# A change to a kernel

A Trainium2 kernel in raw Bass. Each change is traced through the code before it is run; then its result is given, and at the end why.

## The inputs

The reference program's inputs, by name, type and shape:

~~~text
x: float32 [3125, 256]
src: int32 [50000]
dst: int32 [50000]
edge_attr_16: float32 [50000, 16]
edge_type_3: int32 [50000]
node_type_6: int32 [3125]
L0_gnn_Wk: float32 [6, 256, 256]
L0_gnn_bk: float32 [6, 256]
L0_gnn_Wq: float32 [6, 256, 256]
L0_gnn_bq: float32 [6, 256]
L0_gnn_Wv: float32 [6, 256, 256]
L0_gnn_bv: float32 [6, 256]
L0_gnn_relation_pri: float32 [3, 8]
L0_gnn_Wa: float32 [3, 32, 32]
L0_gnn_Wm: float32 [3, 32, 32]
L0_gnn_ln_g: float32 [256]
L0_gnn_ln_b: float32 [256]
L0_mix_Wqkv: float32 [768, 256]
L0_mix_ln1_g: float32 [256]
L0_mix_ln1_b: float32 [256]
L0_mix_W1: float32 [256, 256]
L0_mix_b1: float32 [256]
L0_mix_W2: float32 [256, 256]
L0_mix_b2: float32 [256]
L0_mix_ln2_g: float32 [256]
L0_mix_ln2_b: float32 [256]
L0_ffn_attention_mask: float32 [8, 1, 1, 128]
L0_ffn_wr: float32 [256, 1]
L0_ffn_br: float32 [1]
L0_ffn_w1: float32 [256, 1024]
L0_ffn_b1: float32 [1024]
L0_ffn_w2: float32 [1024, 256]
L0_ffn_b2: float32 [256]
~~~

## The kernel

This version passes the check below. Parts that the changes do not touch are left out, as marked.

~~~python
from contextlib import ExitStack
import numpy as np
import concourse.bass as bass
import concourse.mybir as mybir
F32 = mybir.dt.float32
I32 = mybir.dt.int32
BF16 = mybir.dt.bfloat16
ALU = mybir.AluOpType
ACT = mybir.ActivationFunctionType
AX = mybir.AxisListType.X
ds = bass.ds
P = 128
N, D = 3125, 256
C = D // P
H, DK = 8, 32
NTY, ETY = 6, 3
TH = ETY * H
NT = -(-N // P)
NP = NT * P
LAST = N - (NT - 1) * P
# ... lines 21 to 25 left out
ET = NB * BT
NG = ET // EG
NHG = 2 * NG
# ... lines 29 to 32 left out
WN = 21
KW = WN * ETY
NPASS = -(-N // (2 * WN))
ERAW = -(-ET // P)
UN, CG = 6, 3
# ... lines 38 to 41 left out
SELECT_STEPS = 1 + C + 1 + 4
NU = -(-NG // UN)
# ... lines 44 to 53 stand in the diff
KSEL = max(1, int(0.5 * N)) - 1
EPS_LN, EPS_ATTN = 1e-5, 1e-6
BIG = -3.0e38
EMPTY = -1.0e30
BITS, ROUNDS = 4, 8
GT, NQ, COUNT_AT = 2, 2, 28
# ... lines 60 to 62 left out
def build(nc, a, out):
# ... lines 64 to 67 left out
    xn_d = scratch("xn_scratch", (NP, D))
    mix_d = scratch("mix_scratch", (NP, D))
    agg_d = scratch("agg_scratch", (AR, D))
# ... lines 71 to 74 left out
    with ExitStack() as ctx:
# ... lines 76 to 82 left out
            def take(self, *shape):
                n = int(np.prod(shape))
                v = self.t[:, self.at:self.at + n]
                self.at += n
                assert self.at <= self.size, self.at
                if len(shape) == 2:
                    return v.rearrange("p (a b) -> p a b", b=shape[1])
                if len(shape) == 3:
                    return v.rearrange("p (a b c) -> p a b c", b=shape[1], c=shape[2])
                if len(shape) == 4:
                    return v.rearrange("p (a b c d) -> p a b c d", b=shape[1], c=shape[2], d=shape[3])
                return v
        ident = sb("ident", [P, P])
        identb = sb("identb", [P, P], BF16)
        ones = sb("ones", [P, P])
# ... lines 98 to 101 left out
        vecs = {n: sb("v_" + n, [P, D]) for n in vec_names}
# ... lines 103 to 122 left out
        bad = sb("bad", [P, 2])
# ... lines 124 to 127 left out
        tail_i = sb("tail_i", [P, 2], I32)
        node_i3 = sb("node_i3", [P, NT], I32)
        step_f = sb("step_f", [P, NHG])
        big = Arena("big", NG * C * 2 * KW + RING_BIG * EG * 2 * D)
# ... lines 132 to 145 left out
        base0 = big.take(NHG)
# ... lines 147 to 267 left out
        node_f, last_f, cnt_f, is_head, no_row = (edge.take(NT) for _ in range(5))
        last_i, cnt_i = (edge.take(NT).bitcast(I32) for _ in range(2))
        junk = edge.take(NHG)
# ... lines 271 to 273 left out
        fw2 = big.take(FJ, D)
        stg = [big.take(C, ETY, UN * RW) for _ in range(2)]
        keep = big.take(2, UN // CG, D)
# ... lines 277 to 284 stand in the diff
        cols_c = big.take(C, NP)
        ga, xn = big.take(GR, D), big.take(GR, D)
# ... lines 287 to 295 stand in the diff
        flip_i, top_i, digit_i, theta_i = (big.take(1).bitcast(I32) for _ in range(4))
        reach = big.take(15, NT)
# ... lines 298 to 302 left out
        psum = ctx.enter_context(nc.psum_tensor("ps", [P, 8 * 512], F32))
        ps = [psum[:, i * 512:(i + 1) * 512] for i in range(8)]
        hslot = [psum[:, i * 1024:(i + 1) * 1024] for i in range(2)]
        stage_sems, stage_no, settled = [], [0], [None]
        def sem(name):
            stage_sems.append(nc.alloc_semaphore(name=f"s{stage_no[0]}_{name}"))
            return stage_sems[-1]
# ... lines 310 to 338 left out
        class Chain:
# ... lines 340 to 347 left out
            def due(self):
                self.eng.wait_ge(self.s, self.base + self.n)
# ... lines 350 to 353 left out
        def at_least(eng, event, count):
            if count > 0:
                eng.wait_ge(event, count)
# ... lines 357 to 388 left out
        xn_done, T_ps, cols_done, k_ps, min_done, exp_done, kf_done, acc_done = (
            sem(n) for n in ("xn", "xT_ps", "cols", "k_ps", "kmin", "kexp", "kf", "acc"))
# ... lines 391 to 405 left out
        with nc.Block() as block:
            @block.sync
            def _(sp):
# ... lines 409 to 420 left out
                sp.dma_start(rows[0:LAST, NT - 1, :], x_d[(NT - 1) * P:N, :]).then_inc(s_x, 16)
                full, per = (ERAW - 1) * P * P, ERAW - 1
                rest = (E - full) // P
                tail = E - full - rest * P
                for j, name in enumerate(("src", "dst", "edge_type_3")):
# ... lines 426 to 430 left out
                    sp.dma_start(raw[rest:rest + 1, j, per, 0:tail],
                                 flat_d[full + rest * P:E].rearrange("(r c) -> r c", r=1)).then_inc(s_edges, 16)
# ... lines 433 to 462 left out
                for t in range(ETY):
                    sp.dma_start(q_d[N:NP, t * D:(t + 1) * D], rows[LAST:P, NT - 1, :]).then_inc(s_padst, 16)
# ... lines 465 to 492 left out
            def _(pool):
# ... lines 494 to 502 left out
                c(pool.affine_select(out=ident[:, :], in_=ident[:, :], compare_op=ALU.not_equal, fill=1.0, base=0,
                                     pattern=[[-1, P]], channel_multiplier=1))
                c(pool.memset(tri, 1.0))
                c(pool.affine_select(out=tri, in_=tri, compare_op=ALU.is_ge, fill=0.0, base=-1,
                                     pattern=[[1, P]], channel_multiplier=-1))
# ... lines 508 to 515 left out
                c(pool.affine_select(out=valid[:, :], in_=valid[:, :], compare_op=ALU.is_ge, fill=0.0, base=E - 1,
                                     pattern=[[-P, ET]], channel_multiplier=-1))
                c(pool.memset(hmask, 1.0))
                for v, pat in ((hmask[:, 0:P].rearrange("p (g m) -> p g m", m=DK), [[-DK, 4], [0, DK]]),
                               (hmask[:, P:P + 4], [[-DK, 4]])):
                    c(pool.affine_select(out=v, in_=v, compare_op=ALU.is_ge, fill=0.0, base=0, pattern=pat,
                                         channel_multiplier=1))
                    c(pool.affine_select(out=v, in_=v, compare_op=ALU.is_ge, fill=0.0, base=DK - 1,
                                         pattern=[[-q[0], q[1]] for q in pat], channel_multiplier=-1))
# ... lines 525 to 527 left out
                def inverse_deviations(part):
                    first, end = PARTS[part], PARTS[part + 1]
                    pool.wait_ge(s_var, part + 1)
# ... lines 531 to 563 left out
                def store_kv(t):
# ... lines 565 to 567 left out
                    pool.indirect_dma_start(kv_d[:, :], where(t), tab_kv[:, t.k, :], None).then_inc(g_kvout[t.k], 16)
                def store_q(t):
# ... lines 570 to 572 left out
                    pool.indirect_dma_start(q_d[:, :], where(t), tab_q[:, t.k, :], None).then_inc(g_qout[t.k], 16)
# ... lines 574 to 581 left out
                def gained(t):
                    if t is None:
                        return
                    if t.t == 0:
                        pool.wait_ge(s_pri, 1)
                    seen(pool, m_xh, t)
                    seen(pool, m_c, t.at(-3))
                    pool.tensor_tensor(x1g[:, t.t % 3, :], xh[:, t.k, :], vecs["L0_mix_ln1_g"][:, :], ALU.mult).then_inc(m_xg, 1)
# ... lines 590 to 601 left out
            def _(act):
                def normalise(t):
# ... lines 604 to 607 left out
                    act.activation(rows[:, t, :], rows[:, t, :], ACT.Identity, bias=nmr_all[:, t:t + 1],
                                   scale=rstd_all[:, t:t + 1]).then_inc(xn_done, 1)
# ... lines 610 to 614 left out
                def front(t):
# ... lines 616 to 618 left out
                    act.activation(cols[:, :, t * P:(t + 1) * P], chunks(ps[t % 2][:, 0:D]), ACT.Copy).then_inc(cols_done, 1)
                front(0)
                for t in range(NT):
# ... lines 622 to 624 left out
                    act.activation(kmin[:, t % 2, :], ps[2 + t % 2][:, 0:D], ACT.Relu, scale=-1.0).then_inc(min_done, 1)
# ... lines 626 to 669 left out
                def centre(t):
# ... lines 671 to 675 left out
                    act.activation(xh[:, t.k, :], tx[:, t.k, :], ACT.Identity, bias=nmr[:, t.k:t.k + 1],
                                   scale=rss[:, t.k, 0:1]).then_inc(m_xh, 1)
                def elu(t):
# ... lines 679 to 682 left out
                    act.activation(qmin[:, t.k, :], ps[2][:, 0:D], ACT.Relu, scale=-1.0).then_inc(m_min, 1)
                    seen(act, m_kf, t.at(-2))
                    seen(act, m_min, t)
                    act.activation(qexp[:, t.k, :], qmin[:, t.k, :], ACT.Exp, scale=-1.0).then_inc(m_exp, 1)
# ... lines 687 to 714 left out
            def _(pe):
# ... lines 716 to 721 left out
                pe.matmul(ps[7][:, 256:256 + NTY * NT], ones[:, :], marked, start=True, stop=True).then_inc(s_tysum, 1)
# ... lines 723 to 748 left out
                for t in range(NT):
# ... lines 750 to 782 left out
                    if t == NT - 3:
                        pe.wait_ge(s_bad, 1)
                        pe.wait_ge(s_keys, 3)
                        pe.matmul(ps[7][:, 0:1], ones[:, :], bad[:, 0:1], start=True, stop=True).then_inc(s_badall, 1)
# ... lines 787 to 911 left out
            def _(dve):
# ... lines 913 to 923 left out
                v3 = "p (y t) -> p y t"
# ... lines 925 to 939 left out
                def front(part):
                    dve.wait_ge(s_rstd, part + 1)
                    for t in range(PARTS[part], PARTS[part + 1]):
                        dve.tensor_scalar(rows[:, t, :], rows[:, t, :], mv_all[:, t, 0:1], rstd_all[:, t:t + 1],
                                          ALU.subtract, ALU.mult).then_inc(xn_done, 1)
# ... lines 945 to 993 left out
                def distances():
                    c(dve.tensor_tensor(halves(rel), halves(dstf[:, :]),
                                        base0.rearrange("p (g k) -> p g k", k=1).to_broadcast([P, NHG, 2]), ALU.subtract))
                    c(dve.memset(next0, -BIG))
                    c(dve.tensor_tensor(next0[:, 0:NHG - 1], base0[:, 1:NHG], base0[:, 0:NHG - 1], ALU.subtract))
                def beyond():
                    c(dve.tensor_tensor(halves(past), halves(rel),
                                        next0.rearrange("p (g k) -> p g k", k=1).to_broadcast([P, NHG, 2]), ALU.is_gt))
                    c(dve.tensor_tensor(past, past, valid[:, :], ALU.mult))
                def outside():
# ... lines 1004 to 1009 stand in the diff
                    c(dve.tensor_scalar(pad_f, pad_f, float(NP + P), None, ALU.add))
# ... lines 1011 to 1013 left out
                    c(dve.scalar_tensor_tensor(slot_f, ps[4][:, 0:NS], float(P), slot_f, ALU.mult, ALU.add))
                    c(dve.tensor_tensor(slot_f, slot_f, empty_f, ALU.add))
                    c(dve.tensor_scalar(to_i, slot_f, float(-P), None, ALU.add))
# ... lines 1017 to 1021 left out
                    c(dve.tensor_tensor(vecs["L0_mix_ln2_b"][:, :], vecs["L0_mix_ln2_b"][:, :], vecs["L0_gnn_ln_b"][:, :],
                                        ALU.add))
# ... lines 1024 to 1166 left out
                    cm(dve.scalar_tensor_tensor(x2m[:, t.k, :], x2m[:, t.k, :], mvs[:, 2 + t.k, 0:1], vecs["L0_mix_ln2_g"][:, :],
                                                ALU.subtract, ALU.mult))
                    seen(dve, m_xin, t, 16)
                    cm(dve.tensor_tensor(xr[:, t.k, :], xr[:, t.k, :], vecs["L0_mix_ln2_b"][:, :], ALU.add))
# ... lines 1171 to 1188 left out
            ab, oh, oc, qd, pr, sc, ms, yd, ye, ud, ue = (sem(n) for n in (
# ... lines 1190 to 1259 left out
            def _(pool):
                def rows_of(g):
                    s = g % RING
                    at_least(pool, yd, g - RING + 1)
                    for k in range(EG):
# ... lines 1265 to 1271 stand in the diff
                rows_of(1)
                pool.wait_ge(s_end, 2)
                pool.iota(iota_mi, pattern=[[1, 64]], base=0, channel_multiplier=0).then_inc(s_ni, 1)
# ... lines 1275 to 1281 left out
                for ch in range(C):
                    v = selT[:, ch, :, :].rearrange("p t (g d) -> p t g d", d=DK)
                    c(pool.affine_select(out=v, in_=v, compare_op=ALU.not_equal, fill=1.0, base=-4 * ch,
                                         pattern=[[-H, ETY], [-1, 4], [0, DK]], channel_multiplier=1))
                c(pool.memset(sel96, 0.0))
                for q in range(4):
                    c(pool.affine_select(out=sel96, in_=sel96, compare_op=ALU.not_equal, fill=1.0, base=-TH * q,
                                         pattern=[[-1, TH]], channel_multiplier=1))
                assert c.n == SELECT_STEPS
                n = passes_of(pool)
                with pool.If(n > 1):
                    pool.wait_ge(fb_a, 1)
                    pool.iota(base_i[:, :], pattern=[[WN, NHG]], base=0, channel_multiplier=0)
                    pool.iota(fb_acc.bitcast(I32).rearrange("p a b -> p (a b)")[:, 0:KW + 1], pattern=[[1, KW + 1]], base=0,
                              channel_multiplier=0).then_inc(fb_v3, 1)
                    with pool.Fori(0, NB) as b:
# ... lines 1298 to 1304 left out
                        for k in range(BT):
                            pool.indirect_dma_start(kv[:, k // EG, k % EG, :], None, kv_d[0:N, :],
                                                    bass.IndirectOffsetOnAxis(ap=fb_idx[:, k:k + 1], axis=0)
                                                    ).then_inc(fb_b, 16)
# ... lines 1309 to 1315 stand in the diff
                def distances(g):
                    if not in_range(g):
# ... lines 1318 to 1320 left out
                    at_least(act, oh, g)
# ... lines 1322 to 1324 left out
                    act.activation(ohT[:, g % 2, :], dist, ACT.Relu, bias=ones[:, 0:1], scale=-1.0).then_inc(oh, 1)
                def onehots(g):
# ... lines 1327 to 1339 left out
                    act.activation(oneh[:, g % RING, :, :].rearrange("p k m -> p (k m)"), gap.rearrange("p a m -> p (a m)"),
                                   ACT.Relu, bias=ones[:, 0:1], scale=-1.0).then_inc(oc, 1)
# ... lines 1342 to 1348 left out
                def keep_rows(g):
# ... lines 1350 to 1355 left out
                    act.activation(rows_of_sums(g), sums_of(g), ACT.Copy).then_inc(ye, 1)
                def keep_sums(g):
# ... lines 1358 to 1360 left out
                    act.activation(ustore[:, g, :, :].rearrange("p c (g k) -> p c g k", g=2),
                                   sums_of(g).rearrange("p (c g k) -> p c g k", c=C, g=2)[:, :, :, 0:KW], ACT.Copy
                                   ).then_inc(ue, 1)
# ... lines 1364 to 1386 left out
                def spread_factors(k, ch):
                    act.wait_ge(mB, NB + C * (k - 1) + ch + 1)
                    act.activation(fsp[:, ch, :, :].rearrange("p t (b u) -> p (t b) u", u=2),
                                   fac_ps[ch].rearrange("p (a u) -> p a u", u=1).to_broadcast([P, ETY * NB, 2]),
                                   ACT.Copy).then_inc(s_zk, 1)
# ... lines 1392 to 1395 left out
                act.activation(zsb[0:4 * TH, :], z_ps, ACT.Copy).then_inc(s_zk, 1)
# ... lines 1397 to 1420 left out
            def _(pe):
# ... lines 1422 to 1471 left out
                def spread_maxima(b):
# ... lines 1473 to 1475 left out
                    at_least(pe, sbt, b)
                    pe.matmul(mB_ps, mall[0:TH, b:b + 1].to_broadcast([TH, P]), ident[0:TH, 0:TH],
                              start=True, stop=True).then_inc(mB, 1)
                def turn_bases(k):
                    pe.wait_ge(s_ed, 1 + k)
# ... lines 1481 to 1487 stand in the diff
                for b in range(-1, NB - 1):
                    if b == SEARCH_AT - 2:
# ... lines 1490 to 1531 left out
                with pe.If(n > 1):
# ... lines 1533 to 1538 left out
                    pe.matmul(ps[1][0:TH, 160:161], fb_m, ones[:, 0:1], start=True, stop=True).then_inc(fb_o, 1)
# ... lines 1540 to 1554 left out
            def _(dve):
# ... lines 1556 to 1595 left out
                def subtract(b):
# ... lines 1597 to 1653 left out
                def node_rows(chain, part):
                    if part == 0:
# ... lines 1656 to 1658 left out
                        chain(dve.tensor_copy(cnt_f, cnt_i))
                        chain(dve.tensor_copy(last_f, last_i))
                    elif part == 1:
                        chain(dve.tensor_tensor(last_f, node_f, last_f, ALU.subtract))
                        chain(dve.tensor_scalar(is_head, last_f, 0.0, None, ALU.is_equal))
                        chain(dve.tensor_scalar(no_row, cnt_f, 0.0, None, ALU.is_equal))
# ... lines 1665 to 1678 stand in the diff
                    elif step == 2:
                        tail_rows(chain)
# ... lines 1681 to 1734 left out
                with dve.If(n > 1):
                    dve.wait_ge(s_zk, 1 + C)
                    dve.wait_ge(ue, NG)
# ... lines 1738 to 1762 left out
                    dve.tensor_tensor(fb_s3, fb_s3, mB_ps.rearrange("p (e j) -> p e j", e=1).to_broadcast([P, ET, TH]),
                                      ALU.subtract).then_inc(fb_f1, 1)
# ... lines 1765 to 1821 left out
            s_zrow, s_zst = sem("zero_row"), sem("zero_row_stored")
            sc_first, sc_second, ck_ps, ck_kept = (sem(n) for n in (
                "scaled_first", "scaled_second", "rows_ps", "rows_kept"))
# ... lines 1825 to 1830 stand in the diff
                "xf", "row", "gate"))
            x3_T, x3_Tc, h_ps, hd, y_in, y_ok, out_ok, out_st = (sem(n) for n in (
                "xf_turned", "xf_copied", "h_ps", "h", "y_ps", "y", "out", "out_stored"))
            s_const3, s_cnt, s_tot, s_eq, s_eqsum, vsel = (sem(n) for n in (
                "select_constants", "counted", "counts_summed", "equals_marked", "equals_summed", "select_step"))
# ... lines 1836 to 1840 left out
            def chunks_through(k):
                return min(NCK, (k + 1) * (UN // CG))
            def scale(eng, k, ch):
                n, g0 = unit_groups(k), k * UN
                return eng.tensor_tensor(stg[k % 2][:, ch, :, 0:n * RW].rearrange("p t (g m) -> p t g m", g=n),
                                         ustore[:, g0:g0 + n, ch, :].rearrange("p g (m t) -> p t g m", t=ETY),
                                         fsp[:, ch, :, g0:g0 + n].rearrange("p t (g m) -> p t g m", m=1)
                                         .to_broadcast([P, ETY, n, RW]), ALU.mult)
# ... lines 1849 to 1868 left out
            def _(sp):
                sp.wait_ge(s_fresh, 1)
                sp.wait_ge(s_zrow, 1)
                sp.wait_ge(ue, NG)
                def load_part(i):
                    if i < len(MIX_PARTS):
                        t, n = MIX_PARTS[i]
                        sp.dma_start(rows[:, t:t + n, :], mix_d[t * P:(t + n) * P, :].rearrange("(t p) d -> p t d", p=P)
                                     ).then_inc(mix_in, 16)
                    elif i < len(MIX_PARTS) + C:
                        ch = i - len(MIX_PARTS)
                        sp.dma_start(fw1[:, ch, :], a["L0_ffn_w1"][ch * P:(ch + 1) * P, :]).then_inc(s_fw, 16)
                    elif i < len(MIX_PARTS) + C + 2:
                        j = (i - len(MIX_PARTS) - C) * FS
# ... lines 1883 to 1921 stand in the diff
                for t in range(NT):
                    n = P if t < NT - 1 else LAST
                    sp.wait_ge(out_ok, t + 1)
                    sp.dma_start(out[t * P:t * P + n, :], rows[0:n, t, :]).then_inc(out_st, 16)
                sp.wait_ge(out_st, 16 * NT)
            @block.gpsimd
            def _(pool):
                c = Chain(pool, pc)
                pool.wait_ge(s_fresh, 1)
                pool.wait_ge(s_zst, 16)
# ... lines 1932 to 1960 stand in the diff
                    if not 0 <= t < NT:
                        return
                    pool.wait_ge(ready, t + 1)
# ... lines 1964 to 1984 stand in the diff
            def _(act):
                act.wait_ge(s_fresh, 1)
                for ck in range(NCK):
                    k, n = ck // (UN // CG), chunk_groups(ck) * RW
# ... lines 1989 to 1996 stand in the diff
                def puts(first, last):
                    for t in range(first, last):
                        put(t)
                    return max(first, last)
                def gelu(p, q):
                    w = nodes_in(p)
                    at_least(act, y_in, period(p - 1)[0] if p else 0)
# ... lines 2004 to 2010 left out
                for p in range(NPER + 1):
                    if p == 1:
                        n = puts(n, turned(y_slot(0)))
                    if p < NPER:
# ... lines 2015 to 2025 stand in the diff
                    if ck < 3:
                        pe.wait_ge(ue, NG - 2 + ck)
                    at_least(pe, ck_kept, ck - 3)
                    for ch, scaled in enumerate((sc_first, sc_second)):
                        pe.wait_ge(scaled, k + 1)
                        for t in range(ETY):
# ... lines 2032 to 2050 stand in the diff
                    ins.then_inc(x3_T, 1)
                def turns(first, last):
# ... lines 2053 to 2055 left out
                def up(p, q):
# ... lines 2057 to 2060 left out
                    for j in range(FS):
                        f = q * FS + j
                        for ch in range(C):
                            ins = pe.matmul(hslot[q % 2][:, j * GT * P:j * GT * P + w], fw1[:, ch, f * P:(f + 1) * P],
                                            cols[:, ch, at:at + w], start=(ch == 0), stop=(ch == C - 1))
                    ins.then_inc(h_ps, 1)
                def down(t):
# ... lines 2068 to 2073 stand in the diff
                                        start=(f == 0), stop=(f == FJ - 1))
                    ins.then_inc(y_in, 1)
                def count(slot):
                    r = slot - COUNT_AT
                    if 0 <= r < ROUNDS:
                        pe.wait_ge(x3_Tc, NT)
                        pe.wait_ge(s_cnt, r + 1)
                        pe.matmul(ps[7][:, 0:15], ones[:, :], counts, start=True, stop=True).then_inc(s_tot, 1)
                    elif r == ROUNDS:
                        pe.wait_ge(s_eq, 1)
                        pe.matmul(ps[7][:, 0:2 * NT], ones[:, :], marks.rearrange("p a t -> p (a t)"), start=True, stop=True)
# ... lines 2085 to 2092 stand in the diff
                        for q in range(NQ):
                            up(p, q)
# ... lines 2095 to 2102 left out
            def _(dve):
                c = Chain(dve, vc)
# ... lines 2105 to 2118 stand in the diff
                                      chunks(vecs["L0_ffn_b2"][:, :]), ALU.add).then_inc(y_ok, 1)
                def with_mix_input(i):
                    k = i % GR
                    dve.wait_ge(ga_in[k], 16 * (i // GR + 1))
                    dve.wait_ge(xn_in[k], 16 * (i // GR + 1))
                    dve.tensor_tensor(ga[:, k, :], ga[:, k, :], xn[:, k, :], ALU.add).then_inc(ad, 1)
                def gnn_stats(i):
                    dve.wait_ge(ad, i + 1)
                    dve.bn_stats(sm3[:, i % 3, :], ga[:, i % GR, :]).then_inc(st3, 1)
                def gnn_var(i):
                    dve.wait_ge(st3, i + 1)
                    at_least(dve, r3, 2 * (i - 2))
                    dve.bn_aggr(mv3[:, i % 3, :], sm3[:, i % 3, :]).then_inc(v3, 1)
                def gained(i):
                    dve.wait_ge(v3, i + 1)
                    at_least(dve, rwd, i - 2)
                    dve.scalar_tensor_tensor(gb[:, i % 3, :], ga[:, i % GR, :], mv3[:, i % 3, 0:1], vecs["L0_gnn_ln_g"][:, :],
                                             ALU.subtract, ALU.mult).then_inc(g1, 1)
                def with_rows(i):
                    dve.wait_ge(r3, 2 * i + 2)
# ... lines 2139 to 2144 left out
                def ffn_var(i):
                    dve.wait_ge(st4, i + 1)
                    at_least(dve, r4, 2 * (i - 2))
                    dve.bn_aggr(mv4[:, i % 3, :], sm4[:, i % 3, :]).then_inc(v4, 1)
                def normed(i):
                    dve.wait_ge(r4, 2 * i + 2)
                    dve.wait_ge(v4, i + 1)
                    at_least(dve, x3_T, i - XR + 1)
                    at_least(dve, gt, i - XR + 1)
                    dve.tensor_scalar(x3[:, i % XR, :], gb[:, i % 3, :], mv4[:, i % 3, 0:1], rs4[:, i % 3, 0:1], ALU.subtract,
                                      ALU.mult).then_inc(x3d, 1)
# ... lines 2156 to 2158 left out
                def gate(i):
                    at_least(dve, gt, i)
                    dve.tensor_tensor_reduce(xo2, x3[:, i % XR, :], wr[:, :], 1.0, 0.0, ALU.mult, ALU.add,
                                             w_all[:, i:i + 1]).then_inc(gt, 1)
                def stats_of(i):
                    with_mix_input(i)
# ... lines 2165 to 2178 stand in the diff
                    ffn_stats(1)
                    with_rows(2)
# ... lines 2181 to 2187 left out
                def normalise_pair(a):
# ... lines 2189 to 2200 left out
                    ffn_var(b)
                    row_so_far(a - 1)
# ... lines 2203 to 2208 stand in the diff
                for i in range(3, NT, 2):
                    normalise_pair(i)
# ... lines 2211 to 2217 left out
                dve.wait_ge(s_const3, 1)
# ... lines 2219 to 2313 left out
~~~

## The check

Each version is built for the chip and then run in the instruction-level simulator with its race detector on. The run must end, and the outputs must be finite and agree with the reference within bounds. A version can fail by a data race, a semaphore race, a deadlock, NaN or inf, wrong values, a read of memory that it has not written, or a refusal by the build. The simulator fills memory that was never written with NaN and refuses most reads of bytes that still belong to an earlier tile.

## Change 1, to the kernel above

~~~diff
--- before.py
+++ after.py
@@ -44,10 +44,17 @@
 NCK = -(-NG // CG)
 RW = 2 * WN
 CR = CG * RW
-HW = NHG // 2
-HALF_AT = 8
-T_AT = 1 + NG * RW
-AR = T_AT + NHG
+HALF_AT = 5
+H_OF = (2 * (HALF_AT + 1) * UN, NHG - 2 * (HALF_AT + 1) * UN)
+H_AT = (0, H_OF[0])
+HW = max(H_OF)
+EARLY = 5
+EARLY_AT = HALF_AT + 3
+STATS_AT = 13
+T_AT = 1
+W_AT = T_AT + NHG
+W_HALF = W_AT + H_OF[0] * WN
+AR = W_AT + NHG * WN
 GR, XR = 8, 6
 F = 4 * D
 FJ = F // P
@@ -277,8 +284,8 @@
         fsp = big.take(C, ETY, NG)
         FSP_FREE = max(g for g in range(NG) if g % RING == (big.at - 1 - kv_at) // (EG * 2 * D)) + 1
         zrow = big.take(D)
-        same_h = [vecs[name][0:NHG // 2, 0:NHG] for name in ("L0_mix_ln1_g", "L0_mix_ln1_b")]
-        same_t = [vecs[name][0:NHG // 2, 0:NHG] for name in ("L0_mix_ln2_g", "L0_mix_ln2_b")]
+        same_h = [vecs[name][0:HW, 0:NHG] for name in ("L0_mix_ln1_g", "L0_mix_ln1_b")]
+        same_t = [vecs[name][0:HW, 0:NHG] for name in ("L0_mix_ln2_g", "L0_mix_ln2_b")]
         base_f = vecs["L0_mix_b2"][:, 0:NHG + 1]
         heads, tails, total = wqT, w1T, w2T
         big.reset()
@@ -287,9 +294,9 @@
         gb = big.take(3, D)
         x3 = big.take(XR, D)
         xo2 = big.take(D)
-        fh = big.take(2, FJ, GT * P)
         sm3, mv3, rs3 = big.take(3, 6), big.take(3, 2), big.take(3, 2)
         sm4, mv4, rs4 = big.take(3, 6), big.take(3, 2), big.take(3, 2)
+        fh = big.take(2, FJ, GT * P)
         tri3 = big.take(P)
         limit, room = big.take(1), big.take(1)
         digits_i, cand_i, bits_i = (big.take(15).bitcast(I32) for _ in range(3))
@@ -1004,6 +1011,8 @@
                     c(dve.tensor_tensor(rel, valid[:, :], inw, ALU.subtract))
                     c(dve.tensor_tensor(rel, rel, past, ALU.max))
                     c(dve.tensor_reduce(bad[:, 0:1], rel, AX, ALU.max))
+                    c(dve.scalar_tensor_tensor(bad[:, 0:1], base0[:, H_OF[0]:H_OF[0] + 1], float(EARLY * P), bad[:, 0:1],
+                                               ALU.is_lt, ALU.max))
                     dve.sem_inc(s_bad, 1)
                 def slots():
                     c(dve.tensor_scalar(pad_f, slot_j, float(P), iota_p[:, 0:1], ALU.mult, ALU.add))
@@ -1265,7 +1274,7 @@
                         e = EG * g + k
                         pool.indirect_dma_start(kv_slots[s][:, k, :], None, kv_d[0:N, :],
                                                 bass.IndirectOffsetOnAxis(ap=src_i[:, e:e + 1], axis=0)).then_inc(got[s], 16)
-                pool.iota(tail_i[:, :], pattern=[[HW * WN, 2]], base=1, channel_multiplier=WN)
+                pool.iota(tail_i[:, :], pattern=[[H_AT[1] * WN, 2]], base=W_AT, channel_multiplier=WN)
                 pool.iota(node_i3[:, :], pattern=[[P, NT]], base=0, channel_multiplier=1)
                 pool.wait_ge(s_end, 1)
                 rows_of(0)
@@ -1309,7 +1318,7 @@
                             pool.indirect_dma_start(fb_q[:, k, :], None, q_rows[0:N * ETY, :],
                                                     bass.IndirectOffsetOnAxis(ap=fb_idq[:, k:k + 1], axis=0)
                                                     ).then_inc(fb_b, 16)
-                    pool.iota(tail_i[:, :], pattern=[[HW * WN, 2]], base=1, channel_multiplier=WN)
+                    pool.iota(tail_i[:, :], pattern=[[H_AT[1] * WN, 2]], base=W_AT, channel_multiplier=WN)
                     pool.iota(node_i3[:, :], pattern=[[P, NT]], base=0, channel_multiplier=1).then_inc(fb_v3, 1)
             @block.scalar
             def _(act):
@@ -1481,7 +1490,7 @@
                     for part in range(2):
                         for o in range(2):
                             ins = pe.matmul(ps[0][0:HW, 2 * o + part:2 * o + part + 1],
-                                            base_f[0:1, part * HW + o:part * HW + o + HW], ones[0:1, 0:1], start=True, stop=True)
+                                            base_f[0:1, H_AT[part] + o:H_AT[part] + o + HW], ones[0:1, 0:1], start=True, stop=True)
                     ins.then_inc(s_baseT, 1)
                 pe.wait_ge(s_end, 2)
                 pe.wait_ge(s_ed, 1)
@@ -1665,14 +1674,14 @@
                         chain(dve.scalar_tensor_tensor(no_row, last_f, float(WN), no_row, ALU.is_ge, ALU.max))
                     elif part == 2:
                         chain(dve.scalar_tensor_tensor(last_f, cnt_f, float(WN), last_f, ALU.mult, ALU.add))
-                        chain(dve.scalar_tensor_tensor(cnt_f, cnt_f, float(T_AT + WN - 2), last_f, ALU.add, ALU.subtract))
+                        chain(dve.scalar_tensor_tensor(cnt_f, cnt_f, float(T_AT + WN - W_AT - 1), last_f, ALU.add, ALU.subtract))
                         chain(dve.tensor_tensor(cnt_f, cnt_f, is_head, ALU.mult))
                         chain(dve.tensor_tensor(last_f, last_f, cnt_f, ALU.add))
                     else:
-                        chain(dve.tensor_scalar(cnt_f, last_f, -1.0, float(WN - 1), ALU.mult, ALU.add))
+                        chain(dve.tensor_scalar(cnt_f, last_f, -1.0, float(WN - W_AT), ALU.mult, ALU.add))
                         chain(dve.tensor_tensor(cnt_f, cnt_f, no_row, ALU.mult))
                         chain(dve.tensor_tensor(last_f, last_f, cnt_f, ALU.add))
-                        chain(dve.tensor_scalar(node_i3[:, :], last_f, float(1 - WN), None, ALU.add))
+                        chain(dve.tensor_scalar(node_i3[:, :], last_f, float(W_AT - WN), None, ALU.add))
                 def search(chain, step, k):
                     if step in (0, 1):
                         shared_nodes(chain, step, k)
@@ -1825,6 +1834,7 @@
             ck_st, mix_in = pair("rows_stored"), sem("mix_in")
             s_fw, s_head, s_tails = sem("ffn_weights_in"), pair("heads_in"), pair("tails_in")
             s_total, s_totalk, s_totalst = pair("totals_ps"), pair("totals_kept"), sem("totals_stored")
+            s_earlyst = sem("early_totals_stored")
             ga_in, xn_in = ([sem(f"{n}{k}") for k in range(GR)] for n in ("agg_in", "xn_in"))
             ad, st3, v3, r3, g1, gs, st4, v4, r4, x3d, rwd, gt = (sem(n) for n in (
                 "with_xn", "gnn_stats", "gnn_var", "gnn_rstd", "gained", "summed", "ffn_stats", "ffn_var", "ffn_rstd",
@@ -1883,39 +1893,48 @@
                         sp.dma_start(fw2[:, j:j + FS, :], a["L0_ffn_w2"][j * P:(j + FS) * P, :].rearrange("(j p) d -> p j d", p=P)
                                      ).then_inc(s_fw, 16)
                 def load_heads(part):
-                    sp.dma_start(heads[0:HW, part, :],
-                                 agg_d[1 + part * HW * WN:1 + (part + 1) * HW * WN, :].rearrange("(p s) d -> p s d", s=WN)[:, 0, :]
+                    at = W_AT + H_AT[part] * WN
+                    sp.dma_start(heads[0:H_OF[part], part, :],
+                                 agg_d[at:at + H_OF[part] * WN, :].rearrange("(p s) d -> p s d", s=WN)[:, 0, :]
                                  ).then_inc(s_head[part], 16)
+                def store_totals(m, stored):
+                    sp.dma_start(agg_d[T_AT + H_AT[m]:T_AT + H_AT[m] + H_OF[m], :], total[0:H_OF[m], m, :]).then_inc(stored, 16)
+                def load_xn(t):
+                    at_least(sp, ad, t - GR + 1)
+                    sp.dma_start(xn[:, t % GR, :], xn_d[t * P:(t + 1) * P, :]).then_inc(xn_in[t % GR], 16)
                 sp.dma_start(agg_d[0:1, :], zrow[0:1, :]).then_inc(s_zst, 16)
                 load_part(0)
+                load_part(1)
                 for k in range(NU):
                     sp.wait_ge(ck_kept, chunks_through(k))
                     ck0 = k * (UN // CG)
                     full = sum(1 for ck in range(ck0, chunks_through(k)) if chunk_groups(ck) == CG)
                     if full:
-                        sp.dma_start(agg_d[1 + ck0 * CR:1 + (ck0 + full) * CR, :].rearrange("(c p) d -> p c d", p=CR),
+                        sp.dma_start(agg_d[W_AT + ck0 * CR:W_AT + (ck0 + full) * CR, :].rearrange("(c p) d -> p c d", p=CR),
                                      keep[0:CR, k % 2, 0:full, :]).then_inc(ck_st[k % 2], 16)
                     else:
                         n = chunk_groups(ck0) * RW
-                        sp.dma_start(agg_d[1 + ck0 * CR:1 + ck0 * CR + n, :], keep[0:n, k % 2, 0, :]).then_inc(ck_st[k % 2], 16)
-                    load_part(k + 1)
-                    if k == HALF_AT + 2:
+                        sp.dma_start(agg_d[W_AT + ck0 * CR:W_AT + ck0 * CR + n, :], keep[0:n, k % 2, 0, :]).then_inc(ck_st[k % 2], 16)
+                    if k == HALF_AT + 1:
                         for i in range(2):
                             sp.wait_ge(ck_st[i], 16 * ((HALF_AT + 2 - i) // 2))
                         load_heads(0)
+                    load_part(k + 2)
+                    if k == EARLY_AT:
+                        sp.wait_ge(s_totalk[0], 1)
+                        store_totals(0, s_earlyst)
+                        sp.wait_ge(sc_first, EARLY_AT)
+                        sp.wait_ge(sc_second, EARLY_AT)
+                        for t in range(GR):
+                            load_xn(t)
                 for i in range(2):
                     sp.wait_ge(ck_st[i], 16 * ((NU + 1 - i) // 2))
                 load_heads(1)
-                def load_xn(t):
-                    at_least(sp, ad, t - GR + 1)
-                    sp.dma_start(xn[:, t % GR, :], xn_d[t * P:(t + 1) * P, :]).then_inc(xn_in[t % GR], 16)
-                sp.wait_ge(sc_first, NU)
-                sp.wait_ge(sc_second, NU)
-                for t in range(GR):
-                    load_xn(t)
+                for t in range(EARLY):
+                    sp.wait_ge(ga_in[t], 16)
                 for m in range(2):
-                    sp.wait_ge(s_totalk[m], 1)
-                    sp.dma_start(agg_d[T_AT + m * HW:T_AT + (m + 1) * HW, :], total[0:HW, m, :]).then_inc(s_totalst, 16)
+                    sp.wait_ge(s_totalk[m], 2 - m)
+                    store_totals(m, s_totalst)
                 sp.wait_ge(s_totalst, 32)
                 for t in range(GR, NT):
                     load_xn(t)
@@ -1932,29 +1951,26 @@
                 for i in range(2):
                     pool.wait_ge(ck_st[i], 16 * ((HALF_AT + 2 - i) // 2))
                 def load_tails(part):
-                    pool.indirect_dma_start(tails[0:HW, part, :], None, agg_d[0:1 + (T_AT - 1 if part else (HALF_AT + 1) * UN * RW), :],
-                                            bass.IndirectOffsetOnAxis(ap=tail_i[0:HW, part:part + 1], axis=0)
+                    pool.indirect_dma_start(tails[0:H_OF[part], part, :], None, agg_d[0:AR if part else W_HALF, :],
+                                            bass.IndirectOffsetOnAxis(ap=tail_i[0:H_OF[part], part:part + 1], axis=0)
                                             ).then_inc(s_tails[part], 16)
-                load_tails(0)
-                pool.wait_ge(sc_first, NU)
-                pool.wait_ge(sc_second, NU)
-                pool.iota(digits_i, pattern=[[1, 15]], base=1, channel_multiplier=0)
-                pool.memset(flip_i, -1)
-                pool.memset(top_i, -2 ** 31)
-                c(pool.memset(limit, -BIG))
-                c(pool.memset(tri3, 1.0))
-                c(pool.affine_select(out=tri3, in_=tri3, compare_op=ALU.is_ge, fill=0.0, base=-1,
-                                     pattern=[[1, P]], channel_multiplier=-1))
-                pool.affine_select(out=limit, in_=limit, compare_op=ALU.is_ge, fill=BIG, base=LAST - 1,
-                                   pattern=[[0, 1]], channel_multiplier=-1).then_inc(s_const3, 1)
-                for i in range(2):
-                    pool.wait_ge(ck_st[i], 16 * ((NU + 1 - i) // 2))
-                load_tails(1)
+                def select_constants():
+                    pool.wait_ge(sc_first, NU)
+                    pool.wait_ge(sc_second, NU)
+                    pool.iota(digits_i, pattern=[[1, 15]], base=1, channel_multiplier=0)
+                    pool.memset(flip_i, -1)
+                    pool.memset(top_i, -2 ** 31)
+                    c(pool.memset(limit, -BIG))
+                    c(pool.memset(tri3, 1.0))
+                    c(pool.affine_select(out=tri3, in_=tri3, compare_op=ALU.is_ge, fill=0.0, base=-1,
+                                         pattern=[[1, P]], channel_multiplier=-1))
+                    pool.affine_select(out=limit, in_=limit, compare_op=ALU.is_ge, fill=BIG, base=LAST - 1,
+                                       pattern=[[0, 1]], channel_multiplier=-1).then_inc(s_const3, 1)
                 def gather(t):
                     if t >= NT:
                         return
                     at_least(pool, g1, t - GR + 1)
-                    pool.indirect_dma_start(ga[:, t % GR, :], None, agg_d[0:AR, :],
+                    pool.indirect_dma_start(ga[:, t % GR, :], None, agg_d[0:W_HALF if t < EARLY else AR, :],
                                             bass.IndirectOffsetOnAxis(ap=node_i3[:, t:t + 1], axis=0)
                                             ).then_inc(ga_in[t % GR], 16)
                 def root(t, ready, mv, rs, done):
@@ -1964,21 +1980,31 @@
                     pool.tensor_scalar(rs[:, t % 3, 1:2], mv[:, t % 3, 1:2], EPS_LN, None, ALU.add).then_inc(done, 1)
                     pool.wait_ge(done, 2 * t + 1)
                     pool.tensor_tensor(rs[:, t % 3, 0:1], rs[:, t % 3, 1:2], nhalf[:, 0:1], ALU.pow).then_inc(done, 1)
-                pool.wait_ge(s_totalst, 32)
-                for t in range(3):
+                load_tails(0)
+                pool.wait_ge(sc_first, EARLY_AT)
+                pool.wait_ge(sc_second, EARLY_AT)
+                pool.wait_ge(s_earlyst, 16)
+                for t in range(EARLY):
                     gather(t)
                 root(0, v3, mv3, rs3, r3)
+                root(0, v4, mv4, rs4, r4)
                 root(1, v3, mv3, rs3, r3)
-                root(0, v4, mv4, rs4, r4)
-                gather(3)
-                gather(4)
                 root(2, v3, mv3, rs3, r3)
-                for t in range(1, NT, 2):
-                    if t > 1:
-                        root(t, v3, mv3, rs3, r3)
-                        root(t + 1, v3, mv3, rs3, r3)
+                for i in range(2):
+                    pool.wait_ge(ck_st[i], 16 * ((NU + 1 - i) // 2))
+                load_tails(1)
+                root(1, v4, mv4, rs4, r4)
+                root(2, v4, mv4, rs4, r4)
+                select_constants()
+                for t in range(3, NT, 2):
+                    root(t, v3, mv3, rs3, r3)
+                    root(t + 1, v3, mv3, rs3, r3)
                     root(t, v4, mv4, rs4, r4)
                     root(t + 1, v4, mv4, rs4, r4)
+                    if t == 3:
+                        pool.wait_ge(s_totalst, 32)
+                        gather(5)
+                        gather(6)
                     gather(t + 4)
                     gather(t + 5)
             @block.scalar
@@ -1989,8 +2015,14 @@
                     act.wait_ge(ck_ps, ck + 1)
                     at_least(act, ck_st[k % 2], 16 * (k // 2))
                     act.activation(keep[0:n, k % 2, ck % (UN // CG), :], ps[4 + ck % 4][0:n, 0:D], ACT.Copy).then_inc(ck_kept, 1)
-                act.wait_ge(s_total[0], 1)
-                act.activation(total[0:HW, 0, :], ps[0][0:HW, 0:D], ACT.Copy).then_inc(s_totalk[0], 1)
+                    if ck == chunks_through(EARLY_AT) - 1:
+                        act.wait_ge(s_total[0], 1)
+                        act.activation(total[0:H_OF[0], 0, :], ps[0][0:H_OF[0], 0:D], ACT.Copy).then_inc(s_totalk[0], 1)
+                def keep_totals():
+                    act.wait_ge(s_earlyst, 16)
+                    for m in range(2):
+                        act.wait_ge(s_total[m], 2 - m)
+                        act.activation(total[0:H_OF[m], m, :], ps[5][0:H_OF[m], m * D:(m + 1) * D], ACT.Copy).then_inc(s_totalk[m], 1)
                 def put(t):
                     act.wait_ge(x3_T, t + 1)
                     act.activation(cols[:, :, t * P:(t + 1) * P], chunks(ps[6 + t % 2][:, 0:D]), ACT.Copy).then_inc(x3_Tc, 1)
@@ -2015,11 +2047,21 @@
                         for q in range(NQ):
                             gelu(p, q)
                             n = puts(n, turned(up_slot(p, q)))
+                    if p == 0:
+                        keep_totals()
                     if p > 1:
                         for t in period(p - 1):
                             n = puts(n, turned(y_slot(t)))
             @block.tensor
             def _(pe):
+                def total_of(to, m, parts):
+                    n, at = H_OF[m], H_AT[m]
+                    for part in range(parts):
+                        pe.matmul(to[0:n, :], same_h[part][0:H_OF[part], at:at + n], heads[0:H_OF[part], part, :],
+                                  start=(part == 0), stop=False)
+                        ins = pe.matmul(to[0:n, :], same_t[part][0:H_OF[part], at:at + n], tails[0:H_OF[part], part, :],
+                                        start=False, stop=(part == parts - 1))
+                    return ins
                 pe.wait_ge(s_fresh, 1)
                 for ck in range(NCK):
                     k, n, at = ck // (UN // CG), chunk_groups(ck) * RW, ck % (UN // CG) * CR
@@ -2032,19 +2074,19 @@
                             ins = pe.matmul(ps[4 + ck % 4][0:n, ch * P:(ch + 1) * P], stg[k % 2][:, ch, t, at:at + n],
                                             bd_m[:, t, :], start=(t == 0), stop=(t == ETY - 1))
                     ins.then_inc(ck_ps, 1)
-                for part in range(2):
-                    pe.wait_ge(s_head[part], 16)
+                    if ck == chunks_through(EARLY_AT) - 1:
+                        pe.wait_ge(s_head[0], 16)
+                        pe.wait_ge(s_tails[0], 16)
+                        total_of(ps[0][:, 0:D], 0, 1).then_inc(s_total[0], 1)
+                def all_totals():
+                    pe.wait_ge(s_head[1], 16)
+                    pe.wait_ge(s_tails[1], 16)
                     for m in range(2):
-                        pe.matmul(ps[m][0:HW, 0:D], same_h[part][:, m * HW:(m + 1) * HW], heads[0:HW, part, :],
-                                  start=(part == 0), stop=False)
-                    pe.wait_ge(s_tails[part], 16)
-                    for m in range(2):
-                        ins = pe.matmul(ps[m][0:HW, 0:D], same_t[part][:, m * HW:(m + 1) * HW], tails[0:HW, part, :],
-                                        start=False, stop=(part == 1))
-                        if part == 1:
-                            ins.then_inc(s_total[m], 1)
+                        total_of(ps[5][:, m * D:(m + 1) * D], m, 2).then_inc(s_total[m], 1)
                 def turn(t):
                     pe.wait_ge(x3d, t + 1)
+                    if t < 2:
+                        pe.wait_ge(ck_kept, NCK - 2 + 2 * t)
                     at_least(pe, x3_Tc, t - 1)
                     for ch in range(C):
                         ins = pe.transpose(ps[6 + t % 2][:, ch * P:(ch + 1) * P], x3[:, t % XR, ch * P:(ch + 1) * P], ident[:, :])
@@ -2068,6 +2110,9 @@
                     p, at = period_of(t), place(t) * P
                     pe.wait_ge(hd, (p + 1) * NQ)
                     at_least(pe, y_ok, t - 1)
+                    if t == 1:
+                        pe.wait_ge(s_totalk[0], 2)
+                        pe.wait_ge(s_totalk[1], 1)
                     m = P if t < NT - 1 else LAST
                     for f in range(FJ):
                         ins = pe.matmul(ps[4 + t % 2][0:m, 0:D], fh[:, p % 2, f, at:at + m], fw2[:, f, :],
@@ -2085,8 +2130,11 @@
                         pe.matmul(ps[7][:, 64:64 + NT], tri3, marks[:, 0, :], start=True, stop=True).then_inc(s_eqsum, 1)
                 pe.wait_ge(s_fw, 16 * (C + 2))
                 n = turns(0, 1)
+                pe.wait_ge(s_totalk[0], 1)
                 for p in range(NPER + 1):
                     if p == 1:
+                        all_totals()
+                        pe.wait_ge(ck_kept, NCK)
                         down(0)
                         n = turns(n, turned(y_slot(0)))
                     if p < NPER:
@@ -2105,14 +2153,6 @@
                 dve.wait_ge(s_fresh, 1)
                 dve.wait_ge(s_zk, 1 + C)
                 dve.memset(zrow, 0.0).then_inc(s_zrow, 1)
-                for k in range(NU):
-                    if k == 0 or (k + 1) * UN > NG - 4:
-                        dve.wait_ge(ue, min(NG, max(NG - 4, (k + 1) * UN)))
-                    at_least(dve, ck_ps, chunks_through(k - 2) if k > 1 else 0)
-                    scale(dve, k, 0).then_inc(sc_first, 1)
-                    scale(dve, k, 1).then_inc(sc_second, 1)
-                dve.wait_ge(s_total[1], 1)
-                dve.tensor_copy(total[0:HW, 1, :], ps[1][0:HW, 0:D]).then_inc(s_totalk[1], 1)
                 def keep_y(t):
                     dve.wait_ge(y_in, t + 1)
                     dve.tensor_tensor(cols[:, :, t * P:(t + 1) * P], chunks(ps[4 + t % 2][:, 0:D]),
@@ -2165,14 +2205,12 @@
                     gnn_stats(i)
                     gnn_var(i)
                 def first_three():
-                    stats_of(0)
-                    stats_of(1)
-                    gained(0)
                     with_rows(0)
                     ffn_stats(0)
                     ffn_var(0)
+                    stats_of(1)
+                    normed(0)
                     stats_of(2)
-                    normed(0)
                     gained(1)
                     gained(2)
                     with_rows(1)
@@ -2203,6 +2241,19 @@
                     gate(a - 1)
                     normed(a)
                     normed(b)
+                for k in range(NU):
+                    if k == 0 or (k + 1) * UN > NG - 4:
+                        dve.wait_ge(ue, min(NG, max(NG - 4, (k + 1) * UN)))
+                    at_least(dve, ck_ps, chunks_through(k - 2) if k > 1 else 0)
+                    scale(dve, k, 0).then_inc(sc_first, 1)
+                    scale(dve, k, 1).then_inc(sc_second, 1)
+                    if k == STATS_AT:
+                        with_mix_input(0)
+                    if k == STATS_AT + 1:
+                        gnn_stats(0)
+                        gnn_var(0)
+                    if k == STATS_AT + 2:
+                        gained(0)
                 dve.wait_ge(mix_in, 16 * len(MIX_PARTS))
                 first_three()
                 n = 0
~~~

### Trace

1. Hunks in order.
- Constants: `HALF_AT` = 5, `H_OF`, `H_AT`, `HW`, `EARLY` = 5, `EARLY_AT` = 8, `STATS_AT` = 13. In `agg_d` the totals move to row 1 and the windows to `W_AT`.
- `same_h`/`same_t` get `HW` partitions.
- `fh` is taken after the `sm`/`mv`/`rs` tiles in `big`.
- `outside()` adds one term to `bad`.
- Both `tail_i` iotas, the `base_f` slice and `node_rows` get new offsets.
- New semaphore `s_earlyst`.
- SP: loads move forward. At `k == EARLY_AT` it stores early totals and runs `load_xn(0..7)`. The final stores wait on `s_totalk`.
- Pool: five early gathers into `ga`, roots reordered, `select_constants` placed later.
- ACT: early copy from `ps[0]`, and `keep_totals` from `ps[5]`.
- PE: `total_of`, `all_totals`, new waits in `turn` and `down`.
- DVE: the scale loop moves and now carries tile 0's statistics. `first_three` is reordered.

2. Sizes. The old code has `HW = NHG // 2` ≤ 128, and `HALF_AT = 8` covering half 0 needs 54 ≥ NG/2, so NG ≤ 108. `STATS_AT + 2` = 15 needs NU ≥ 16, so NG ≥ 91. `EG`, `NB` and the ring constants are left out. NG = 100 is taken as a working value: NHG = 200, `H_OF` = (72, 128), `HW` = 128, NU = 17, NCK = 34. The `base_f` slice for part 1, o = 1 is 73:201, inside `NHG + 1` = 201. Shapes close.

3. Indices. `W_AT` = 201, `W_HALF` = 201 + 72·21 = 1713, `AR` = 4401.
- Part 2 for a head gives last + (cnt + 1 + 21 − 201 − 1 − last) = cnt − 180. The final step adds 201 − 21 = 180, leaving cnt. The old form gave `T_AT` + 19 − 20 = cnt + `T_AT` − 1, which also equals cnt for `T_AT` = 1.
- `no_row` gives (21 − 201) + 180 = 0, the zero row.
- Early gathers read inside `0:W_HALF`. The new `bad` term flags `base0[72]` < 640. With about 200 windows over 3125 nodes that base is near 1100, so nodes 0..639 lie in half 0.

4. Are the early reads of `agg_d` covered?
- `load_heads(0)` at k = 6 waits `ck_st[0]` ≥ 16·(7//2) = 48 (units 0, 2, 4) and `ck_st[1]` ≥ 48 (units 1, 3, 5). Six units hold 6·6·42 = 1512 = 72·21 rows.
- Unit 6's store, also on `ck_st[0]`, is issued just before that wait. It follows `ck_kept` for unit 6, and ACT held those copies behind `ck_st[0]` ≥ 48, so 48 was already reached.
- `load_tails(0)` declares rows 0:1713, which include totals rows 1..72. The early store follows `s_totalk[0]` ← `s_total[0]` ← `s_tails[0]`, so it is ordered after that read.
- The final stores follow `ga_in[0..4]` ≥ 16, which orders them after the early gathers.
- `load_tails(1)` precedes them through `s_tails[1]` → `all_totals` → `keep_totals`.

5. Do the early writers hit live arena bytes? `big.reset()` makes the second layout alias the first.
- `cols_c` takes 2·3200 = 6400 words, `ga` covers 6400..8447, `xn` 8448..10495, `gb` up to 11263, `x3` up to 12799, `xo2` up to 13055, and the small tiles up to 13115.
- The guard `sc_first`/`sc_second` ≥ 8 frees `ustore` groups 0..47. At C·2·KW = 252 words per group that is 12096 words, if `ustore` starts the arena.
- `ga` and `xn` end below that. `sm3`/`mv3`/`gb` are first written at k ≥ 14, after 15 units.
- Those writes come from DVE, the engine that read `ustore`. DVE has waited on `ck_ps` for unit k − 2, which implies those scales finished.
- The line placing `ustore` is left out.

6. PSUM banks.
- The early total uses `ps[0]`, and PE waits `s_totalk[0]` ≥ 1 before `up` writes `hslot[0]`.
- With NCK = 34, `turn(0)` on `ps[6]` waits `ck_kept` ≥ 32, covering ck 30. `turn(1)` on `ps[7]` waits for 34.
- `all_totals` writes `ps[5]`, last used by ck 33 (33 % 4 = 1), and `pe.wait_ge(ck_kept, NCK)` comes after it. `up(0, ·)` needs columns of tile 0, so `turn(0)` and its wait for 32 ran earlier.
- In `ps[5]`, group m = 0 finishes before m = 1 starts. The Trainium skill, "PSUM — Partial Sum Buffer", says the opening matmul clears bits and not data, so m = 0's sum survives.

7. The reader of `ps[5]`. PE runs `total_of(ps[5][:, m * D:(m + 1) * D], m, 2).then_inc(s_total[m], 1)` for m = 0, then m = 1.
- ACT for m = 0 waits only `s_total[0]` ≥ 2, then reads `ps[5][0:72, 0:256]`.
- That increment fires after m = 0's four matmuls, while m = 1's four matmuls into `ps[5][0:128, 256:512]` follow with no wait.
- Both accesses are in bank 5 and share quadrants 0–2.
- ACT's earlier waits are those of its chunk loop and before it, `s_earlyst` and the gelu/put waits of period 0. All of these precede `all_totals`, so none of them orders the copy after m = 1.
- PE's waits on `s_totalk` appear only in `down(1)`, which comes later.
- The same page states that a TensorE write and a ScalarE read on one bank × quadrant collide even at disjoint columns.
- The old code avoided this with `ps[0]` and `ps[1]`, one bank per half. The pair here is unordered: a bank conflict.

8. Deadlock?
- DVE at k = 13 waits `ga_in[0]` and `xn_in[0]`, which need `s_earlyst` and scales up to unit 7. At k = 8, SP needs `s_totalk[0]`, produced after chunk 17. All of this is reachable.
- Pool runs `root(0, v3)`, `root(0, v4)`, then `root(1, v3)`, matching DVE's `gnn_var(0)`, `ffn_var(0)`, `stats_of(1)`.
- At t = 3, Pool waits `s_totalst` ≥ 32. That needs PE at p = 1, past period 0 and its interleaved turns. Tiles up to 4 can be normalised without `gather(5)`. How far `turned(up_slot(0, q))` reaches is left out, so no cycle is shown.

9. Semaphores. `s_total[0]` takes 1 then 2, with waits at 1 and 2. `s_totalk[0]` does the same. `s_totalst` is waited at its full 32. `xn_in` and `ga_in` have one DMA in flight per slot. `mix_in` is waited at its full count.

10. Weighing. The index, layout and semaphore checks close on printed lines. The fault shown in full is step 7: ACT's read of bank 5 is ordered after m = 0 only, while PE keeps writing m = 1 into the same bank, on every schedule. A cycle at `s_totalst` remains possible but rests on unprinted lines. The forecast is a data race by PSUM bank conflict on `ps[5]`.

Verdict before the run: it fails with a data race (chance of passing: 22 in 100).

### Result

The version failed with a data race.

~~~text
PsumBankConflict: PSUM bank conflict (core 0): Activation READ(ps) and the earlier PE WRITE(ps) both use PSUM bank 5, partitions 0-31, and nothing orders them: the earlier instruction is PE instruction #2327 and engine Activation is only synchronized with PE instructions through #2323.
Prior Instruction I-18637 :  PE Matmult out=[dt.float32@ps_set+2816:[[4096, 124], [1, 256]]] in=[dt.float32@wmix_set+768:[[2048, 124], [1, 256]], dt.float32@v_L0_mix_ln2_b_set+72:[[256, 124], [1, 124]]] start_tensor_calc=False stop_tensor_calc=True tile_size=(128, 128) tile_position=(0, 0)  update:S[s2_totals_ps1]++1
Current Instruction I-18107 : ACT Activation wait:S[s2_totals_ps0]>=2 out=[dt.float32@wmix_set+1024:[[2048, 72], [1, 256]]] in=[dt.float32@ps_set+2560:[[4096, 72], [1, 256]], 0, 1, 0] func=ActivationFunctionType.Copy  update:S[s2_totals_kept0]++1
~~~

## Trying a fix

Step 7 found this: current I-18107 is ACT's m = 0 copy from `ps[5]`, released at `s_total[0]` ≥ 2 (#2323). Prior I-18637 is PE's m = 1 closing matmul #2327, 124 partitions in bank 5. Both copies must wait for both totals.

~~~diff
--- before.py
+++ after.py
@@ -2023,4 +2023,5 @@
                     for m in range(2):
                         act.wait_ge(s_total[m], 2 - m)
+                    for m in range(2):
                         act.activation(total[0:H_OF[m], m, :], ps[5][0:H_OF[m], m * D:(m + 1) * D], ACT.Copy).then_inc(s_totalk[m], 1)
                 def put(t):
~~~

ACT now passes `s_total[1]` ≥ 1, set by the last matmul into `ps[5]`, before either copy. `all_totals` waits for no result of `keep_totals` between its halves, so no cycle is added, and `down(1)` still waits for both copies before it reuses the bank. No tile or semaphore is added. What remains is a second fault that the first one hid, in the late gathers, the arena reuse or the wait on `s_totalst`, where some lines are unprinted. Chance of passing: 79 in 100.

The patched version passed the check.

The run confirms the patch: with the first copy held until `s_total[1]` ≥ 1, no conflict on `ps[5]` is left, and no second fault showed in the simulator; the patched version was not run on a chip. Only the m = 0 copy gains a wait: the m = 1 copy already came after both. The patch cures the fault and gives up only the forbidden overlap of ACT's first copy with PE's m = 1 matmuls.

## Why change 1 failed

The deciding rule is in the message and in the Trainium skill, "PSUM — Partial Sum Buffer": a TensorE write and a ScalarE read on one bank × quadrant collide even at disjoint columns. That page says an overlap on the chip raises `PSUM_COLLISION` and readers mostly get wrong data, so a chip would be harmed whenever the two overlap (not run). Before the change, the halves sat in separate banks, `ps[0]` and `ps[1]`.

The trace in hindsight. Step 7 decided it and named the exact pair. Step 2 guessed "NG = 100"; the message's 124 partitions give NHG = 196, NG = 98, `HW` = 124, NCK = 33. False as a result:
- Step 2: `H_OF` = (72, 128) is (72, 124), and the `base_f` slice "73:201" is 73:197, inside `NHG + 1` = 197.
- Step 3: "`W_AT` = 201", "1713", "`AR` = 4401" are 197, 1709, 4313; the offset 180 is 176. Step 4 repeats 1713 in "rows 0:1713".
- Step 6: "last used by ck 33" is ck 29; the `turn` waits are 31 and 33, not 32 and 34.
- Step 7: "0:128" is 0:124.

Step 7 was also wrong that PE's waits on `s_totalk` "appear only in `down(1)`": `pe.wait_ge(s_totalk[0], 1)` stands before the loop over `p`. It covers the early copy from `ps[0]`, so the conclusion holds.

Step 4 checked only the order of the early reads and did not note that no printed line writes totals rows 1 to 196 before `load_tails(0)` declares rows among them. The patched version adds no such write and passed the check. Steps 5, 6 and 8 rested on left-out lines, so step 10 was wrong that the index, layout and semaphore checks "close on printed lines". Step 8's possible cycle at `s_totalst` did not occur in the patched version's simulator run, which keeps that wait.

To carry over. When two matmul results move into column ranges of one PSUM bank, check that a ScalarE or VectorE access to either range is ordered, before or after, against every matmul into that bank and quadrant, not just against its own group.
